# A change to a kernel

A Trainium2 kernel in raw Bass. Each change is traced through the code before it is run; then its result is given, and at the end why.

## The inputs

From the reference program:

~~~python
kernel_name = 'mk_gnn_preln_d2_gnn_r8_443d4d'
~~~

The reference program's inputs, by name, type and shape:

~~~text
x: float32 [6250, 256]
src: int32 [106250]
dst: int32 [106250]
edge_attr_4: float32 [106250, 4]
edge_attr_8: float32 [106250, 8]
node_vec1: float32 [6250, 1]
L0_gnn_sc_w0: float32 [64, 64]
L0_gnn_sc_w1: float32 [64, 64]
L0_gnn_lin1_w0: float32 [64, 64]
L0_gnn_lin1_w1: float32 [64, 64]
L0_gnn_fc_w1: float32 [8, 64]
L0_gnn_fc_w2: float32 [64, 256]
L0_gnn_lin2_w00: float32 [64, 64]
L0_gnn_lin2_w01: float32 [64, 64]
L0_gnn_lin2_w10: float32 [64, 64]
L0_gnn_lin2_w11: float32 [64, 64]
L1_gnn_W1: float32 [256, 256]
L1_gnn_att_src1: float32 [4, 64]
L1_gnn_att_dst1: float32 [4, 64]
L1_gnn_b1: float32 [256]
L1_gnn_W2: float32 [256, 256]
L1_gnn_att_src2: float32 [4, 64]
L1_gnn_att_dst2: float32 [4, 64]
L1_gnn_b2: float32 [256]
~~~

## The kernel

This version passes the check below. Parts that the changes do not touch are left out, as marked.

~~~python
import math
from contextlib import ExitStack
import concourse.bass as bass
from concourse import mybir
F32 = mybir.dt.float32
I32 = mybir.dt.int32
BF16 = mybir.dt.bfloat16
ALU = mybir.AluOpType
ACT = mybir.ActivationFunctionType
AX = mybir.AxisListType
P = 128
NODES, EDGES, FEAT = 6250, 106250, 256
MUL, HEADS, HID = 64, 4, 64
# ... lines 14 to 25 left out
SUMS = HEADS * HEAD
ROW = SUMS + HEADS
RING = 8
SCORED = 32
SCORED_GROUPS = SLOTS // SCORED
STEPS_IN = SCORED // 2
HALF = SCORED // 2
SELS = 4
PARTS = 3
# ... lines 35 to 51 left out
def blocks_of_pairs(nc, s, eng, engine):
    held = {}
    def block(pair):
        first = pair // 8 * 8
        if first not in held:
# ... lines 57 to 149 left out
        s.arena = sb("arena", [P, 2 * SCORED * ROW])
# ... lines 151 to 154 left out
        s.e8 = s.arena[:, 8192:8192 + 2 * P].rearrange("p (u e) -> p u e", u=2)
        s.h2 = s.arena[:, 8448:8448 + 4 * P].rearrange("p (q a e) -> p q a e", q=2, a=2)
# ... lines 157 to 159 left out
        s.w8 = sb("w8", [P, 8 * P])
        s.ps = ctx.enter_context(nc.psum_tensor("ps", [P, 8, 512], F32))
# ... lines 162 to 179 left out
def prepare(nc, s, a):
# ... lines 181 to 183 left out
    (g_sd, _), = s.swdge("got_ints", 1, [0])
    (g_e4, _), = s.swdge("got_floats", 1, [0])
# ... lines 186 to 189 left out
    wt, wz, hc_ok, t_ok, t_sb, mm_ok, mm_used, y_ok = (s.sem(n) for n in
# ... lines 191 to 197 left out
    def part(n, room="sums", dt=F32, shape=None):
        held = rooms[room]
        v = held[0][:, held[1]:held[1] + n]
        held[1] += n
        assert held[1] <= held[2]
        if dt is not F32:
            v = v.bitcast(dt)
        return v.rearrange(shape[0], **shape[1]) if shape else v
# ... lines 206 to 218 left out
    keep, d1, until, last = (part(SLOT_COLS, "sums", F32, by_e) for _ in range(4))
# ... lines 220 to 247 left out
    with nc.Block() as block:
        @block.sync
        def _(sp):
# ... lines 251 to 253 left out
            def rows(n):
# ... lines 255 to 257 left out
            sp.wait_ge(wz, 1)
            for h in range(2):
                for n, (half, name) in enumerate(((lo, "lin1_w1" if h else "lin1_w0"), (hi, "lin1_w1"),
                                                  (lo, "sc_w1" if h else "sc_w0"), (hi, "sc_w1"))):
                    sp.dma_start(w[half, h, n * MUL:(n + 1) * MUL], a[name]).then_inc(wt, 16)
# ... lines 263 to 288 left out
            def lines():
                sp.wait_ge(rep_ok, 1)
                by_kind = s.line_rows.rearrange("(c g) (t x) -> t c g x", g=P // SCORED, t=6)
                for n in range(6):
                    sp.dma_start(by_kind[n], base6[0:SLOT_CHUNKS, n, :].rearrange("c (g s) -> c g s", s=SCORED)).then_inc(put, 16)
# ... lines 294 to 305 left out
        def _(pool):
# ... lines 307 to 315 left out
            for dst, src, got in ((sd, a["sd_rows"], g_sd), (prev, a["prev_rows"], g_sd), (e4, a["ea4_rows"], g_e4)):
                for c in range(SLOT_CHUNKS):
                    pool.indirect_dma_start(out=dst[:, c, :], out_offset=None, in_=src,
                                            in_offset=bass.IndirectOffsetOnAxis(ap=t_slot[:, c:c + 1], axis=0)).then_inc(got, 16)
        @block.vector
        def _(dve):
            step = Chain(dve, dv)
            norm = Chain(dve, nv)
            scale = Chain(dve, ds_)
            v = nc.vector
            q8 = slice(0, SLOT_CHUNKS)
            def slots():
# ... lines 328 to 348 left out
                v.tensor_reduce(cnt, c3, AX.X, ALU.add).then_inc(q_ok, 1)
# ... lines 350 to 396 left out
            def lines():
# ... lines 398 to 410 left out
                v.memset(by_s(D)[:, :, SCORED - 1:SCORED], -BIG).then_inc(rep_ok, 1)
# ... lines 412 to 444 left out
            v.memset(s.wk[:, 0:512], 0.0).then_inc(wz, 1)
# ... lines 446 to 469 left out
        def _(pe):
# ... lines 471 to 500 left out
            pe.wait_ge(wt, 16 * 8)
# ... lines 502 to 510 left out
        def _(act):
# ... lines 512 to 514 left out
            def slots():
                for c in range(SLOT_CHUNKS):
# ... lines 517 to 519 left out
                    nc.scalar.activation(s.edge_x[:, :, c * P:(c + 1) * P],
                                         s.ps[:, 4 + c % 2, :].rearrange("p (q e) -> p q e", e=P), ACT.Copy).then_inc(ev, 1)
# ... lines 522 to 571 left out
def project(nc, s, src_of, src_ready, src_used, widths, t_ok, t_sb, mm_ok, mm_used, hT):
# ... lines 573 to 589 left out
    def copy_t(dve, k, u):
# ... lines 591 to 593 left out
        nc.vector.tensor_copy(hT[:, u, :, :].rearrange("p h n -> p (h n)"), s.ps[:, u, 0:FEAT]).then_inc(t_sb, 1)
    return pe_tile, copy_t
def pool_wait(pool, s, sem, value):
    pool.wait_ge(sem, value)
    if not isinstance(value, int):
        pool.sem_inc(s.passed)
def conv_edges(nc, s, a):
    wt, wz, idx_ok, pre_ok, h_ok, w_ok, msg_ok, sel_ok, agg_ok, zero_ok, z_ok = (s.sem(n) for n in
        ("weights", "weights_zero", "idx_ok", "pre_ok", "h_ok", "w_ok", "msg_ok", "sel_ok", "agg_ok", "zero_ok", "z_ok"))
    x_ok, v_ok = s.sem("x_ok"), s.sem("v_ok")
    got = s.swdge("ring", RING, [SLOTS // RING * 16] * RING)
# ... lines 605 to 614 stand in the diff
    vt = tail[:, RING * FEAT + 2 * P:RING * FEAT + 4 * P].rearrange("p (k f) -> p k f", k=2)[:, :, 0:MUL]
# ... lines 616 to 638 stand in the diff
        @block.gpsimd
        def _(pool):
            for g in range(GROUPS):
                u = g % 4
                pool.wait_ge(idx_ok, g + 1)
                for n in range(GROUP):
                    slot = g * GROUP + n
                    r = slot % RING
                    if n % 2 == 0 and slot >= RING:
                        pool.wait_ge(x_ok, (slot - RING) // 2 + 1)
                    pool.indirect_dma_start(out=ring[:, r, :], out_offset=None, in_=s.y_rows,
                                            in_offset=bass.IndirectOffsetOnAxis(ap=rows_of[:, u, n:n + 1], axis=0)).then_inc(got[r][0], 16)
        @block.scalar
        def _(act):
            def stage(g):
                u = g % 4
# ... lines 655 to 666 stand in the diff
                for k in range(2):
                    slot = 2 * pair + k
                    arrived, before = got[slot % RING]
                    act.wait_ge(arrived, (slot // RING + 1) * 16 + before)
                    x, o = ring[:, slot % RING, :], xs[:, pair % 3, k, :]
                    for c in range(1, 4):
                        nc.scalar.activation(o[:, 192 + 64 * c:640].rearrange("p (t f) -> p t f", f=MUL)[:, 0:4:3, :],
                                             x.rearrange("p (t f) -> p t f", f=MUL)[:, 0:c + 1:c, :], ACT.Copy, scale=s.edge_x[:, c, slot:slot + 1])
                    last = nc.scalar.activation(o[:, 0:256], x, ACT.Copy, scale=s.edge_x[:, 0, slot:slot + 1])
                last.then_inc(x_ok, 1)
# ... lines 677 to 709 stand in the diff
                if pair >= 3:
                    pe.wait_ge(z_ok, pair - 2)
# ... lines 712 to 734 stand in the diff
            iota2 = s.iota[:, :].unsqueeze(1).broadcast_to([P, 2, P])
            def select(pair):
                if pair >= 4:
                    dve.wait_ge(agg_ok, pair - 3)
                v.tensor_tensor(sel[:, pair % 4, :, :], iota2, s.dst_x[:, 2 * pair:2 * pair + 2].unsqueeze(2).broadcast_to([P, 2, P]),
                                ALU.is_equal).then_inc(sel_ok, 1)
            def messages(pair):
# ... lines 742 to 748 stand in the diff
                thrice = lambda lo: w[:, :, lo:lo + 64].unsqueeze(2).broadcast_to([P, 2, 3, MUL])
                v.tensor_tensor(three(m[:, :, 64:256]), thrice(192), three(x[:, :, 64:256]), ALU.mult)
# ... lines 751 to 755 left out
                v.tensor_tensor(both(m), w[:, :, 0:128].rearrange("p k (c f) -> p k c f", c=2), both(x[:, :, 0:512]), ALU.mult).then_inc(msg_ok, 1)
# ... lines 757 to 775 left out
def conv_out(nc, s, a):
    wt, wz, ld_ok, t_ok, t_sb, mm_ok, x_ok, dv, w_ok = (s.sem(n) for n in
# ... lines 778 to 787 left out
    with nc.Block() as block:
        @block.sync
        def _(sp):
            sp.wait_ge(wz, 1)
            for n, (name, o) in enumerate(parts):
                sp.dma_start(w[n % 2 * 64:n % 2 * 64 + 64, n // 2, o * MUL:(o + 1) * MUL], a[name]).then_inc(wt, 16)
            def tile(k, u):
                if not peeled(k, 2):
                    sp.wait_ge(x_ok, k - 1)
                sp.dma_start(res[:, u, :], s.res_rows[bass.ds(k * P, P), :]).then_inc(loaded[u], 16)
                if not peeled(k, 2):
                    keep(k - 2)
            def keep(k):
                sp.dma_start(s.res_rows[bass.ds(k * P, P), :], s.xr[:, bass.ds(k, 1), :].rearrange("p o f -> p (o f)")).then_inc(kept, 16)
# ... lines 802 to 807 left out
        def _(pe):
            pe.wait_ge(w_ok, 1)
# ... lines 810 to 825 left out
        def _(act):
            def tile(k, u):
                if not peeled(k, 2):
                    act.wait_ge(t_ok, k - 1)
                nc.scalar.activation(zb[:, u, :], s.z[:, bass.ds(k * 512, 512)], ACT.Copy).then_inc(zc, 1)
            run_tiles(act, BLOCKS, 2, tile)
        @block.vector
        def _(dve):
            v = nc.vector
            step = Chain(dve, dv)
            v.memset(s.wk[:, 0:1024], 0.0).then_inc(wz, 1)
            step(v.tensor_scalar(aout, s.acol[:, :], AGG_SCALE, None, ALU.mult))
            dve.wait_ge(wt, 16 * 8)
            v.tensor_scalar(w[64:128, 3, 0:MUL], w[64:128, 3, 0:MUL], 1.0 / math.sqrt(3.0), None, ALU.mult).then_inc(w_ok, 1)
# ... lines 840 to 855 left out
def gat_nodes(nc, s, a):
# ... lines 857 to 867 left out
    with nc.Block() as block:
        @block.sync
        def _(sp):
            w.load(sp)
            def store(k, u):
                sp.wait_ge(q["mm_used"], k + 1)
                sp.dma_start(s.h_rows[0][bass.ds(k * P, P), :], hrow[:, u, :]).then_inc(stored[u], 16)
# ... lines 875 to 890 left out
        def _(dve):
# ... lines 892 to 895 left out
            def evacuate(k, u):
# ... lines 897 to 903 left out
                v.tensor_copy(s.asd[:, bass.ds(k, 1), :].rearrange("p o h -> p (o h)"), ps[:, FEAT:FEAT + 8]).then_inc(q["mm_used"], 1)
            run_ahead(dve, BLOCKS, lambda k, u: copy_t(dve, k, u), evacuate)
class attention_weights:
# ... lines 907 to 912 left out
    def load(self, sp):
        q, a, nc = self.q, self.a, self.nc
        sp.dma_start(self.all[:, :, 0:FEAT], a["W" + self.name].rearrange("(h p) f -> p h f", p=P)).then_inc(q["wt"], 16)
        sp.wait_ge(q["att_z"], 1)
        with nc.allow_non_contiguous_dma(reason="512 words, once"):
            for n, kind in enumerate(("src", "dst")):
                for h in range(HEADS):
                    sp.dma_start(self.att[h % 2 * 64:h % 2 * 64 + 64, h // 2, n * 4 + h:n * 4 + h + 1],
                                 a[f"att_{kind}{self.name}"][h:h + 1, :].rearrange("o c -> c o")).then_inc(q["wt"], 16)
    def multiply(self, pe):
        q, s, nc = self.q, self.s, self.nc
        pe.wait_ge(q["wt"], 16 * 9)
# ... lines 925 to 934 left out
    def place(self, dve):
# ... lines 936 to 940 left out
        v.tensor_copy(self.all[:, :, FEAT:FEAT + 8], s.ps[:, 5, 0:16].rearrange("p (h f) -> p h f", h=2)).then_inc(q["prep_ok"], 1)
def gat_edges(nc, s, h_rows):
    idx_ok, parts_ok, hot_ok, look_ok, own_ok, asc_ok, tr_ok, scan_ok, max_ok, maxT_ok = (s.sem(n) for n in
# ... lines 944 to 946 left out
    abs_ok, sel_ok, msg_ok, agg_ok, z_ok, dv, up_ok = (s.sem(n) for n in
# ... lines 948 to 950 left out
    got = s.swdge("got_h", 2, [t * SCORED * 16 for t in turns])
    ring = s.big_ring
    o = [0]
    def part(n, dt=F32):
        v = s.aux[:, o[0]:o[0] + n]
        o[0] += n
        return v if dt is F32 else v.bitcast(dt)
    sel = part(SELS * 2 * P).rearrange("p (b k n) -> p b k n", b=SELS, k=2)
    away = part(2 * 2 * P).rearrange("p (b k n) -> p b k n", b=2, k=2)
    hot = part(HALF * P, BF16).rearrange("p (u e) -> p u e", u=2)
    lo_bc = part(HALF * P, BF16).rearrange("p (u e) -> p u e", u=2)
    seg = part(2 * 4 * P).rearrange("p (u t e) -> p u t e", u=2, t=4)
    parts = part(BLOCKS * 8 * PARTS // 2, BF16).rearrange("p (k q n) -> p k q n", q=PARTS, n=8)
# ... lines 964 to 972 stand in the diff
    factor = part(HEADS)
    lin = part(2 * 6 * SCORED).rearrange("p (u t n) -> p u t n", u=2, t=6)
    ends, lines, linesT = (part(2 * SCORED).rearrange("p (t n) -> p t n", t=2) for _ in range(3))
    chain_f, chain_b = (part(SCORED) for _ in range(2))
    prev, fresh = part(1), part(1)
    fall, f1, fe = (part(HEADS)[0:1, :] for _ in range(3))
    assert o[0] <= BLOCKS * FEAT
    heads = lambda t: t.rearrange("p (h s) -> p h s", h=HEADS)
# ... lines 981 to 988 stand in the diff
    with nc.Block() as block:
        @block.gpsimd
        def _(pool):
            def gather(g, u):
                pool_wait(pool, s, idx_ok, g + 1)
                for n in range(SCORED):
                    if n % 2 == 0 and not peeled(g, 2):
                        pool_wait(pool, s, agg_ok, (g - 2) * STEPS_IN + n // 2 + 1)
                    pool.indirect_dma_start(out=ring[:, u * SCORED + n, :], out_offset=None, in_=h_rows,
                                            in_offset=bass.IndirectOffsetOnAxis(ap=s.idx[:, u, n:n + 1], axis=0)).then_inc(got[u][0], 16)
            run_all(SCORED_GROUPS, 2, gather)
        @block.sync
        def _(sp):
            lo_lines = s.lo_rows.rearrange("(t k) e -> t (k e)", k=HALF)
            def load(g, u):
                for i in range(2):
                    if not (isinstance(g, int) and g == 0):
                        sp.wait_ge(hot_ok, (g - 1) * 2 + i + 1)
                    sp.dma_start(lo_bc[:, i, :], lo_lines[bass.ds(g * 2 + i, 1), :].broadcast_to([P, HALF * P])).then_inc(lo_in[i], 16)
                if not peeled(g, 2):
                    sp.wait_ge(max_ok, g - 1)
                for h in range(HEADS):
                    sp.dma_start(seg[h * SCORED:(h + 1) * SCORED, u, :, :].rearrange("p t e -> p (t e)"),
                                 s.seg_rows[bass.ds(g * SCORED, SCORED), :]).then_inc(seg_in[u], 16)
                if not peeled(g, 2):
                    sp.wait_ge(f1_ok, g - 1)
                sp.dma_start(lin[:, u, :, :].rearrange("p t n -> p (t n)"), s.line_rows[bass.ds(g, 1), :].broadcast_to([P, 6 * SCORED])).then_inc(lin_in[u], 16)
            run_all(SCORED_GROUPS, 2, load)
        @block.scalar
# ... lines 1018 to 1027 stand in the diff
                    act.wait_ge(fall_ok, g)
                nc.scalar.activation(heads(x3[:, 1, :]), ring[:, u * SCORED:(u + 1) * SCORED, SUMS:ROW].rearrange("p s h -> p h s"), ACT.Copy).then_inc(asc_ok, 1)
                if more:
                    stage(g + 2, u)
            def exps(g, u):
                act.wait_ge(diff_ok, g + 1)
                if not peeled(g, 2):
                    act.wait_ge(msg_ok, (g - 1) * STEPS_IN)
                nc.scalar.activation(ex[:, u, :], diff, ACT.Exp).then_inc(ex_ok, 1)
# ... lines 1037 to 1046 left out
            def select(g, q):
                pair = g * STEPS_IN + q
                act.wait_ge(abs_ok, pair + 1)
                if not (isinstance(g, int) and g == 0 and q < SELS):
                    act.wait_ge(agg_ok, pair - SELS + 1)
                nc.scalar.activation(sel[:, q % SELS, :, :].rearrange("p k n -> p (k n)"),
                                     away[:, q % 2, :, :].rearrange("p k n -> p (k n)"), ACT.Relu, scale=-1.0, bias=1.0).then_inc(sel_ok, 1)
            def ahead(g, q, n):
                return (g, q + n) if q + n < STEPS_IN else (g + 1, q + n - STEPS_IN)
            def group(g, u, final=False, more=True):
                for q in range(STEPS_IN):
                    if not (final and q + 4 >= STEPS_IN):
                        distance(*ahead(g, q, 4))
                    if not (final and q + 3 >= STEPS_IN):
                        select(*ahead(g, q, 3))
# ... lines 1062 to 1069 stand in the diff
            stage(0, 0)
            stage(1, 1)
            for q in range(4):
# ... lines 1073 to 1079 stand in the diff
            run_all(last_group - 2, 2, group)
            group(last_group - 2, (last_group - 2) % 2, more=True)
            group(last_group - 1, (last_group - 1) % 2, more=False)
            group(last_group, last_group % 2, final=True)
        @block.tensor
        def _(pe):
            t = nc.tensor
            block_of = blocks_of_pairs(nc, s, pe, mybir.EngineType.PE)
            pe.wait_ge(parts_ok, 1)
            def look_up(g, u, q):
                pair = g * STEPS_IN + q
# ... lines 1091 to 1104 stand in the diff
                if not (isinstance(g, int) and g == 0):
                    pe.wait_ge(scan_ok, g)
                t.transpose(scT, x3[:, 1, :], s.ident[:, :]).then_inc(tr_ok, 1)
            def maxima(g):
                pe.wait_ge(max_ok, g + 1)
                if not (isinstance(g, int) and g == 0):
                    pe.wait_ge(fall_ok, g)
                t.transpose(max_ps, seg_max, s.ident[:, :])
                t.transpose(row_ps, linesT[:, 0, 0:1], s.ident[:, :]).then_inc(maxT_ok, 1)
            def scale(g):
                pe.wait_ge(f1_ok, g + 1)
                pe.wait_ge(sel_ok, g * STEPS_IN + 1)
                t.matmul(scale_ps, sel[0:1, 0, 0, :], f1, start=True, stop=True).then_inc(scale_ok, 1)
            def collect(g, u, q):
                pair = g * STEPS_IN + q
                pe.wait_ge(msg_ok, pair + 1)
                pe.wait_ge(sel_ok, pair + 1)
                if not (isinstance(g, int) and g == 0 and q < 4):
                    pe.wait_ge(z_ok, g * ADDS + 1 + q - 3 if q >= 4 else (g - 1) * ADDS + 1 + q - 3 + STEPS_IN)
# ... lines 1124 to 1145 left out
        def _(dve):
# ... lines 1147 to 1149 left out
            chain = Chain(dve, dv, CHAINED)
            def one_hot(g, i):
                dve.wait_ge(lo_in[i], g * 16 + 16)
# ... lines 1153 to 1158 stand in the diff
                dve.wait_ge(tr_ok, g + 1)
                v.tensor_tensor_scan(run_f[:, ::-1], seg[:, u, 0, :], scT, -BIG, ALU.add, ALU.max).then_inc(scan_ok, 1)
                dve.wait_ge(scan_ok, g + 1)
                chain(v.tensor_tensor_scan(run_b[:, ::-1], seg[:, u, 1, ::-1], run_f, -BIG, ALU.add, ALU.max))
            def carry(g, u):
                A, B, C, D, E = (lin[:, u, n, :] for n in range(5))
                first, back = ends[:, 0, :], ends[:, 1, :]
# ... lines 1166 to 1168 left out
                chain(v.transpose(ends, runs[:, :, 0:SCORED]))
                v.tensor_tensor(first[:, 0:1], first[:, 0:1], fresh, ALU.max)
                chain(v.tensor_tensor_scan(chain_b[:, ::-1], B[:, ::-1], back[:, ::-1], -BIG, ALU.add, ALU.max))
                v.tensor_tensor(lines[:, 1, 0:SCORED - 1], chain_b[:, 1:SCORED], D[:, 0:SCORED - 1], ALU.add)
                chain(v.tensor_tensor_scan(chain_f, A, first, -BIG, ALU.add, ALU.max))
                v.tensor_copy(prev, chain_f[:, SCORED - 1:SCORED])
                chain(v.tensor_tensor(lines[:, 0, 1:SCORED], chain_f[:, 0:SCORED - 1], C[:, 1:SCORED], ALU.add))
                if not (isinstance(g, int) and g == 0):
                    dve.wait_ge(maxT_ok, g)
                chain(v.transpose(linesT, lines))
            def maxima(g, u):
                chain(v.scalar_tensor_tensor(seg_m, seg[:, u, 2, :], linesT[:, 0, 0:1], run_b, ALU.add, ALU.max))
# ... lines 1181 to 1187 stand in the diff
                flat = w3.rearrange("p t n -> p (t n)")
                chain(v.scalar_tensor_tensor(flat, flat, 0.2, flat, ALU.mult, ALU.max))
                if not (isinstance(g, int) and g == 0):
                    dve.wait_ge(ex_ok, g)
                v.tensor_tensor(diff, w3[:, 1, :], w3[:, 0, :], ALU.subtract).then_inc(diff_ok, 1)
                v.tensor_tensor(rise, w3[:, 0, :], w3[:, 2, :], ALU.subtract)
                chain(v.tensor_tensor(fall, at0(row_ps), at0(x3[0:1, 2, :]), ALU.max))
                ends = s.last_x[:, bass.ds(g * SCORED, SCORED)].unsqueeze(1).broadcast_to([P, HEADS, SCORED])
                v.tensor_tensor(ring[:, u * SCORED:(u + 1) * SCORED, SUMS:ROW].rearrange("p s h -> p h s"), heads(rise), ends, ALU.mult).then_inc(tail_ok, 1)
                chain(v.tensor_tensor(fall, fall, at0(ad[0:1, :]), ALU.add))
# ... lines 1198 to 1200 left out
            def fallen(g, u):
                dve.wait_ge(f_ok, g + 1)
                v.scalar_tensor_tensor(f1, fe, -1.0, lin[0:1, u, 5, 0:1].broadcast_to([1, HEADS]), ALU.add, ALU.mult).then_inc(f1_ok, 1)
            def rescale(g):
                block = block_of(g * STEPS_IN)
                dve.wait_ge(scale_ok, g + 1)
                v.tensor_scalar(factor, scale_ps, 1.0, None, ALU.add).then_inc(factor_ok, 1)
# ... lines 1208 to 1211 left out
                v.tensor_tensor(dst, dst, factor.unsqueeze(2).broadcast_to([P, HEADS, HEAD]), ALU.mult).then_inc(z_ok, 1)
            def message(g, u, q):
# ... lines 1214 to 1217 left out
                rows = ring[:, r:r + 2, 0:SUMS].rearrange("p k (h f) -> p k h f", h=HEADS)
                e = heads(ex[:, u, :])[:, :, 2 * q:2 * q + 2].rearrange("p h k -> p k h").unsqueeze(3).broadcast_to([P, 2, HEADS, HEAD])
                v.tensor_tensor(rows, rows, e, ALU.mult).then_inc(msg_ok, 1)
# ... lines 1221 to 1227 left out
            def group(g, u, final=False):
                for q in range(STEPS_IN):
                    if q + 2 < STEPS_IN:
                        message(g, u, q + 2)
                    elif not final:
                        message(g + 1, 1 - u, q + 2 - STEPS_IN)
                    if q == 0:
                        if not (isinstance(g, int) and g == 0):
                            add(g - 1, STEPS_IN - 1)
                        rescale(g)
                    else:
                        add(g, q - 1)
                    if not final:
# ... lines 1241 to 1246 stand in the diff
            step(v.tensor_copy(wide, parts[:, :, 0, :]))
            step(v.tensor_tensor(rest, s.asd[:, :, :], wide, ALU.subtract))
            step(v.tensor_copy(parts[:, :, 1, :], rest))
# ... lines 1250 to 1253 left out
                one_hot(0, i)
            v.memset(prev, -BIG)
# ... lines 1256 to 1261 stand in the diff
                message(0, 0, q)
            run_all(last_group, 2, group)
            group(last_group, last_group % 2, True)
            add(last_group, STEPS_IN - 1)
def own_shares(nc, s, exp_ok, sums_ok, room):
    own, share, rec = (room[:, n * BLOCKS * HEADS:(n + 1) * BLOCKS * HEADS].rearrange("p (k h) -> p k h", h=HEADS) for n in range(3))
    sums = s.sums.rearrange("p (k f) -> p k f", f=ROW)
    total = sums[:, :, 0:SUMS].rearrange("p k (h f) -> p k h f", h=HEADS)[:, :, :, HID]
    def on_act(act):
        nc.scalar.activation(own, sums[:, :, SUMS:ROW], ACT.Exp, scale=-1.0).then_inc(exp_ok, 1)
# ... lines 1272 to 1279 left out
def gat_between(nc, s, a):
# ... lines 1281 to 1285 left out
    def part(n, room="arena"):
        held = rooms[room]
        held[1] += n
        return held[0][:, held[1] - n:held[1]]
# ... lines 1290 to 1295 left out
    ps = s.ps
# ... lines 1297 to 1300 left out
    with nc.Block() as block:
        @block.sync
        def _(sp):
            w.load(sp)
            sp.dma_start(s.bias[:, :], a["b1"].rearrange("(o n) -> o n", o=1).broadcast_to([P, FEAT])).then_inc(q["bias_ok"], 16)
            def load(k, u):
                if not peeled(k, B):
                    sp.wait_ge(q["own_t"], k - B + 1)
                sp.dma_start(hself[:, u, :], s.h_rows[0][bass.ds(k * P, P), :]).then_inc(loaded[u], 16)
            def store(k, u):
                sp.wait_ge(q["mm_used"], k + 1)
                sp.dma_start(s.h_rows[1][bass.ds(k * P, P), :], hrow[:, u, :]).then_inc(stored[u], 16)
# ... lines 1313 to 1316 left out
        def _(pool):
            pool.wait_ge(q["bias_ok"], 16)
            pool.wait_ge(q["shared"], 3)
            def own(k, u):
                pool.wait_ge(loaded[u], (k - u) * (16 // B) + 16)
                if not peeled(k, B):
                    pool.wait_ge(q["x_ok"], k - B + 1)
                pool.tensor_tensor(by_head(t[:, u, :]), feats(hself[:, u, :]), wide(share, k), ALU.mult).then_inc(q["own_t"], 1)
# ... lines 1325 to 1329 left out
        def _(act):
            own_act(act)
            def negative(k, u):
                act.wait_ge(q["x_ok"], k + 1)
                nc.scalar.activation(neg[:, u, :], x[:, u, :], ACT.Relu, scale=-1.0).then_inc(q["neg_ok"], 1)
            def exp(k, u):
# ... lines 1336 to 1338 left out
                nc.scalar.activation(e[:, u, :], neg[:, u, :], ACT.Exp, scale=-1.0).then_inc(q["exp_ok"], 1)
            def copy_t(k, u):
# ... lines 1341 to 1343 left out
                nc.scalar.activation(hT[:, u, :, :].rearrange("p h n -> p (h n)"), ps[:, u % 4, 0:FEAT], ACT.Copy).then_inc(q["tr_sb"], 1)
            def evacuate(k, u):
# ... lines 1346 to 1351 left out
                nc.scalar.activation(s.asd[:, bass.ds(k, 1), :].rearrange("p o h -> p (o h)"), ps[:, 4 + u % 4, FEAT:FEAT + 8], ACT.Copy).then_inc(q["mm_used"], 1)
# ... lines 1353 to 1393 left out
def gat_out(nc, s, a, out):
# ... lines 1395 to 1399 left out
    def part(n):
        v = s.arena[:, o[0]:o[0] + n]
        o[0] += n
        return v
# ... lines 1404 to 1411 left out
    with nc.Block() as block:
        @block.sync
        def _(sp):
            sp.dma_start(s.bias[:, :], a["b2"].rearrange("(o n) -> o n", o=1).broadcast_to([P, FEAT])).then_inc(q["bias_ok"], 16)
            def load(k, u):
                if not peeled(k, B):
                    sp.wait_ge(q["own_t"], k - B + 1)
                sp.dma_start(hself[:, u, :], s.h_rows[1][bass.ds(k * P, P), :]).then_inc(loaded[u], 16)
            def residual(k, u):
                if not peeled(k, B):
                    sp.wait_ge(q["out_ok"], k - B + 1)
                sp.dma_start(res[:, u, :], s.res_rows[bass.ds(k * P, P), :]).then_inc(res_in[u], 16)
            run_stages(sp, BLOCKS, B, [load, lambda k, u: None, residual])
        @block.gpsimd
        def _(pool):
            pool.wait_ge(q["bias_ok"], 16)
            pool.wait_ge(q["shared"], 3)
            def own(k, u):
                pool.wait_ge(loaded[u], (k - u) * (16 // B) + 16)
                if not peeled(k, B):
                    pool.wait_ge(q["x_ok"], k - B + 1)
                pool.tensor_tensor(by_head(t[:, u, :]), feats(hself[:, u, :]), wide(share, k), ALU.mult).then_inc(q["own_t"], 1)
# ... lines 1434 to 1438 left out
        def _(act):
            own_act(act)
            act.wait_ge(q["shared"], 3)
            def divide(k, u):
# ... lines 1443 to 1445 left out
                for h in range(HEADS):
                    last = nc.scalar.activation(x[:, u, h * HID:(h + 1) * HID], sums[:, h, 0:HID], ACT.Copy,
                                                scale=rec[:, bass.ds(k, 1), h:h + 1].rearrange("p o h -> p (o h)"))
                last.then_inc(q["x_mul"], 1)
            def negative(k, u):
                act.wait_ge(q["x_ok"], k + 1)
                nc.scalar.activation(neg[:, u, :], x[:, u, :], ACT.Relu, scale=-1.0).then_inc(q["neg_ok"], 1)
            def exp(k, u):
# ... lines 1454 to 1456 left out
                nc.scalar.activation(e[:, u, :], neg[:, u, :], ACT.Exp, scale=-1.0).then_inc(q["exp_ok"], 1)
            def store(k, u):
                act.wait_ge(q["out_ok"], k + 1)
                n = min(P, NODES - k * P) if isinstance(k, int) else P
                act.dma_start(out[bass.ds(k * P, n), :], row[0:n, u, :]).then_inc(stored[u], 16)
# ... lines 1462 to 1482 left out
def kernel(**inputs):
# ... lines 1484 to 1488 left out
    def rows(x, count, fill):
# ... lines 1490 to 1520 left out
~~~

## The check

Each version is built for the chip and then run in the instruction-level simulator with its race detector on. The run must end, and the outputs must be finite and agree with the reference within bounds. A version can fail by a data race, a semaphore race, a deadlock, NaN or inf, wrong values, a read of memory that it has not written, or a refusal by the build. The simulator fills memory that was never written with NaN and refuses most reads of bytes that still belong to an earlier tile.

## Change 1, to the kernel above

~~~diff
--- before.py
+++ after.py
@@ -605,10 +605,10 @@
     got8 = [s.sem("got8") for _ in range(2)]
     PAIRED = SLOTS // 2
     QUADS = PAIRED // 2
+    OCTETS = PAIRED // 4
     msg = s.arena[:, 0:4096].rearrange("p (b k f) -> p b k f", b=4, k=2)
     xs = s.arena[:, 4096:7936].rearrange("p (b k f) -> p b k f", b=3, k=2)
     sel = s.arena[:, 7936:8960].rearrange("p (b k n) -> p b k n", b=4, k=2)
-    h2 = s.arena[:, 8960:9472].rearrange("p (q a e) -> p q a e", q=2, a=2)
     tail = s.arena[:, 9472 + 4 * SLOT_COLS:2 * SCORED * ROW]
     ring = tail[:, 0:RING * FEAT].rearrange("p (r f) -> p r f", f=FEAT)
     e8 = tail[:, RING * FEAT:RING * FEAT + 2 * P].rearrange("p (u e) -> p u e", u=2)
@@ -616,23 +616,26 @@
     rows_of = s.idx[:, :, :].rearrange("p u n -> p (u n)").rearrange("p (u n) -> p u n", n=GROUP)
     w8 = s.w8[:, :].rearrange("p (q m) -> p q m", q=8)
     ps = s.ps
-    w2 = tail[:, RING * FEAT + 4 * P:RING * FEAT + 8 * P]
-    pre = lambda quad: ps[:, quad % 2, 0:256]
-    layer2 = lambda pair: ps[:, 2 + pair % 3, :].rearrange("p (k f) -> p k f", k=2)
+    w2 = tail[:, RING * FEAT + 4 * P:RING * FEAT + 6 * P]
+    h2 = [s.arena[:, 8960:9472], tail[:, RING * FEAT + 6 * P:RING * FEAT + 10 * P]]
+    hidden = lambda pair: h2[pair // 4 % 2][:, pair % 4 * P:(pair % 4 + 1) * P]
+    pre = ps[:, 0, :]
+    halves = lambda quad: ps[:, 1 + quad % 2 * 2:3 + quad % 2 * 2, :]
+    layer2 = lambda pair: halves(pair // 2)[:, :, pair % 2 * FEAT:(pair % 2 + 1) * FEAT]
     collected = lambda pair: ps[:, 5 + pair % 3, :]
     with nc.Block() as block:
         @block.sync
         def _(sp):
-            sp.wait_ge(wz, 2)
+            sp.wait_ge(wz, 1)
             for n in range(GROUP):
                 sp.dma_start(w8[8 * n:8 * n + 8, n // 2, n % 2 * 64:n % 2 * 64 + 64], a["fc_w1"]).then_inc(wt, 16)
             for h in range(2):
-                sp.dma_start(w2[h * 64:(h + 1) * 64, h * FEAT:(h + 1) * FEAT], a["fc_w2"]).then_inc(wt, 16)
+                sp.dma_start(w2[h * 64:(h + 1) * 64, :], a["fc_w2"]).then_inc(wt, 16)
             for pair in range(PAIRED):
                 g, u = pair // 8, pair // 8 % 2
                 block = sp.value_load(s.blk[0:1, 2 * pair:2 * pair + 1], min_val=max(0, pair - PAIRS + 1), max_val=min(pair, BLOCKS - 1))
                 if pair % 8 == 0 and g >= 2:
-                    sp.wait_ge(pre_ok, (g - 1) * 4)
+                    sp.wait_ge(pre_ok, (g - 1) * 2)
                     sp.wait_ge(got8[u], g // 2 * 128)
                 row = pair % 8 * 16
                 sp.dma_start(e8[row:row + 16, u, :], a["ea8_rows"][bass.ds((pair - block) * 16, 16), :]).then_inc(got8[u], 16)
@@ -655,12 +658,11 @@
                 if g >= 4:
                     act.wait_ge(got[RING - 1][0], ((g - 3) * GROUP // RING) * 16 + got[RING - 1][1])
                 nc.scalar.activation(rows_of[:, u, :], s.src_x[:, bass.ds(g * GROUP, GROUP)], ACT.Copy).then_inc(idx_ok, 1)
-            def silu(quad):
-                act.wait_ge(pre_ok, quad + 1)
-                if quad >= 2:
-                    act.wait_ge(w_ok, 2 * (quad - 1))
-                nc.scalar.activation(h2[:, quad % 2, :, :].rearrange("p a e -> p (a e)"), pre(quad), ACT.Silu,
-                                     scale=1.0 / math.sqrt(8.0)).then_inc(h_ok, 1)
+            def silu(octet):
+                act.wait_ge(pre_ok, octet + 1)
+                if octet >= 2:
+                    act.wait_ge(w_ok, 2 * (octet - 1))
+                nc.scalar.activation(h2[octet % 2], pre, ACT.Silu, scale=1.0 / math.sqrt(8.0)).then_inc(h_ok, 1)
             def scaled(pair):
                 if pair >= 3:
                     act.wait_ge(msg_ok, pair - 2)
@@ -677,33 +679,33 @@
             for g in range(3):
                 stage(g)
             silu(0)
-            silu(1)
             for pair in range(PAIRED):
-                quad = (pair - 3) // 2 + 2
-                if pair >= 3 and pair % 2 and quad < QUADS:
-                    silu(quad)
+                if pair % 4 == 0 and pair // 4 + 1 < OCTETS:
+                    silu(pair // 4 + 1)
                 if pair % 8 == 1 and pair // 8 + 3 < GROUPS:
                     stage(pair // 8 + 3)
                 scaled(pair)
         @block.tensor
         def _(pe):
             pe.wait_ge(wt, 16 * (GROUP + 2))
-            def first(quad):
-                g, q = quad // 4, quad % 4
-                u = g % 2
-                if q == 0:
+            def first(octet):
+                g, u = octet // 2, octet // 2 % 2
+                if octet % 2 == 0:
                     pe.wait_ge(got8[u], (g // 2 + 1) * 128)
+                if octet >= 1:
+                    pe.wait_ge(h_ok, octet)
+                for n in range(4):
+                    last = nc.tensor.matmul(pre[:, n * P:(n + 1) * P], w8[:, octet % 2 * 4 + n, :], e8[:, u, :], start=True, stop=True)
+                last.then_inc(pre_ok, 1)
+            def second(quad):
+                pe.wait_ge(h_ok, quad // 2 + 1)
                 if quad >= 2:
-                    pe.wait_ge(h_ok, quad - 1)
-                for b in range(2):
-                    last = nc.tensor.matmul(pre(quad)[:, b * P:(b + 1) * P], w8[:, 2 * q + b, :], e8[:, u, :], start=True, stop=True)
-                last.then_inc(pre_ok, 1)
-            def second(pair):
-                quad = pair // 2
-                pe.wait_ge(h_ok, quad + 1)
-                if pair >= 3:
-                    pe.wait_ge(msg_ok, pair - 2)
-                nc.tensor.matmul(ps[:, 2 + pair % 3, :], h2[:, quad % 2, pair % 2, :], w2, start=True, stop=True).then_inc(w_ok, 1)
+                    pe.wait_ge(msg_ok, 2 * quad - 2)
+                for pair in (2 * quad, 2 * quad + 1):
+                    for k in range(2):
+                        rows = slice(k * 64, (k + 1) * 64)
+                        last = nc.tensor.matmul(layer2(pair)[:, k, :], hidden(pair)[rows, :], w2[rows, :], start=True, stop=True)
+                last.then_inc(w_ok, 1)
             def collect(pair):
                 pe.wait_ge(msg_ok, pair + 1)
                 pe.wait_ge(sel_ok, pair + 1)
@@ -712,23 +714,21 @@
                 for k in range(2):
                     last = nc.tensor.matmul(collected(pair), sel[:, pair % 4, k, :], msg[:, pair % 4, k, :], start=(k == 0), stop=(k == 1))
                 last.then_inc(agg_ok, 1)
-            for quad in range(4):
-                first(quad)
-                if quad < 2:
-                    second(2 * quad)
-                    if quad < 1:
-                        second(1)
+            first(0)
+            for quad in range(2):
+                second(quad)
+            first(1)
+            first(2)
             for pair in range(PAIRED):
-                if pair % 2 == 0 and pair // 2 + 4 < QUADS:
-                    first(pair // 2 + 4)
-                if pair + 3 < PAIRED:
-                    second(pair + 3)
+                if pair % 4 == 3 and (pair + 9) // 4 < OCTETS:
+                    first((pair + 9) // 4)
+                if pair % 2 and (pair + 3) // 2 < QUADS:
+                    second((pair + 3) // 2)
                 collect(pair)
         @block.vector
         def _(dve):
             v = nc.vector
             v.memset(s.w8[:, :], 0.0).then_inc(wz, 1)
-            v.memset(w2, 0.0).then_inc(wz, 1)
             v.memset(s.z[:, 0:BLOCKS * 512], 0.0).then_inc(zero_ok, 1)
             dve.wait_ge(zero_ok, 1)
             block_of = blocks_of_pairs(nc, s, dve, mybir.EngineType.DVE)
@@ -742,7 +742,7 @@
                 dve.wait_ge(x_ok, pair + 1)
                 x, w, m = xs[:, pair % 3, :, :], layer2(pair), msg[:, pair % 4, :, :]
                 v.tensor_tensor(vt, x[:, :, 448:512], x[:, :, 512:576], ALU.add).then_inc(v_ok, 1)
-                dve.wait_ge(w_ok, pair + 1)
+                dve.wait_ge(w_ok, pair // 2 + 1)
                 if pair >= 4:
                     dve.wait_ge(agg_ok, pair - 3)
                 three = lambda t: t.rearrange("p k (c f) -> p k c f", c=3)
@@ -964,9 +964,10 @@
     parts_flat = parts.rearrange("p k q n -> p (k q n)")
     rest = part(BLOCKS * 8).rearrange("p (k n) -> p k n", n=8)
     wide = part(BLOCKS * 8).rearrange("p (k n) -> p k n", n=8)
-    x3 = part(3 * P).rearrange("p (t n) -> p t n", t=3)
+    x4 = part(4 * P).rearrange("p (t n) -> p t n", t=4)
+    x3, ad, looked_up = x4[:, 0:3, :], x4[:, 3, :], x4[:, 2:4, :].rearrange("p t (h s) -> p (t h) s", s=SCORED)
     w3 = part(3 * P).rearrange("p (t n) -> p t n", t=3)
-    ad, seg_m, seg_max, diff, rise = (part(P) for _ in range(5))
+    seg_m, seg_max, diff, rise = (part(P) for _ in range(4))
     runs = part(2 * P).rearrange("p (t n) -> p t n", t=2)
     run_f, run_b = runs[:, 0, :], runs[:, 1, :]
     ex = part(2 * P).rearrange("p (u n) -> p u n", u=2)
@@ -981,8 +982,9 @@
     at0 = lambda t: heads(t)[:, :, 0]
     ps = s.ps
     bank = [0, 1, 6, 7]
-    looked = ps[:, 2, 0:256].rearrange("p (q s) -> p q s", s=SCORED)
-    scT, scale_ps, max_ps, row_ps = ps[:, 3, 0:P], ps[:, 4, 0:HEADS], ps[:, 5, 0:P], ps[0:1, 5, P:2 * P]
+    WIDE = 8 * PARTS
+    looked = [ps[:, b, 0:HALF * WIDE] for b in (2, 4)]
+    scT, scale_ps, max_ps, row_ps = ps[:, 3, 0:P], ps[:, 3, P:P + HEADS], ps[:, 5, 0:P], ps[0:1, 5, P:2 * P]
     ADDS = STEPS_IN + 1
     CHAINED = 13
     last_group = SCORED_GROUPS - 1
@@ -1018,10 +1020,6 @@
         def _(act):
             def stage(g, u):
                 nc.scalar.activation(s.idx[:, u, :], s.src_x[:, bass.ds(g * SCORED, SCORED)], ACT.Copy).then_inc(idx_ok, 1)
-            def own(g, u):
-                act.wait_ge(look_ok, (g + 1) * STEPS_IN)
-                nc.scalar.activation(x3[:, 2, :], ps[:, 2, 0:P], ACT.Copy)
-                nc.scalar.activation(ad, ps[:, 2, P:2 * P], ACT.Copy).then_inc(own_ok, 1)
             def source(g, u, more):
                 act.wait_ge(got[u][0], ((g - u) * 8 + 16) * SCORED + got[u][1])
                 if not (isinstance(g, int) and g == 0):
@@ -1062,8 +1060,6 @@
                     if not final:
                         if q == 7:
                             source(g + 1, 1 - u, more)
-                        if q == 10:
-                            own(g + 1, 1 - u)
                         if q == 13:
                             exps(g + 1, 1 - u)
                             falls(g + 1, 1 - u)
@@ -1073,7 +1069,6 @@
                 distance(0, q)
                 if q:
                     select(0, q - 1)
-            own(0, 0)
             source(0, 0, True)
             exps(0, 0)
             falls(0, 0)
@@ -1091,14 +1086,12 @@
                 i = q // (HALF // 2)
                 block = block_of(pair)
                 pe.wait_ge(hot_ok, g * 2 + i + 1)
-                if q == 0 and not (isinstance(g, int) and g == 0):
-                    pe.wait_ge(own_ok, g)
+                if q % (HALF // 2) == 0 and g > 0:
+                    pe.wait_ge(own_ok, (g - 1) * 2 + i + 1)
                 for k in range(2):
-                    n = 2 * q + k
-                    e = n % HALF * P
-                    for w in range(PARTS):
-                        last = t.matmul(looked[:, :, n], hot[:, i, e:e + P], parts_flat[:, bass.ds(block * (8 * PARTS) + 8 * w, 8)],
-                                        start=(w == 0), stop=(w == PARTS - 1), skip_group_check=True)
+                    n = (2 * q + k) % HALF
+                    last = t.matmul(looked[i][:, n * WIDE:(n + 1) * WIDE], hot[:, i, n * P:(n + 1) * P],
+                                    parts_flat[:, bass.ds(block * WIDE, WIDE)], start=True, stop=True)
                 last.then_inc(look_ok, 1)
             def source(g):
                 pe.wait_ge(asc_ok, g + 1)
@@ -1153,6 +1146,10 @@
                 if not (isinstance(g, int) and g == 0):
                     dve.wait_ge(look_ok, (g - 1) * STEPS_IN + (i + 1) * (STEPS_IN // 2))
                 v.tensor_scalar(hot[:, i, :], lo_bc[:, i, :], s.p_f[:, :], None, ALU.is_equal).then_inc(hot_ok, 1)
+            def own(g, i):
+                dve.wait_ge(look_ok, g * STEPS_IN + (i + 1) * (STEPS_IN // 2))
+                found = looked[i].rearrange("p (s w n) -> p n s w", w=PARTS, n=8)
+                v.tensor_reduce(looked_up[:, :, i * HALF:(i + 1) * HALF], found, AX.X, ALU.add).then_inc(own_ok, 1)
             def scans(g, u):
                 chain.begin(g)
                 dve.wait_ge(seg_in[u], (g - u) * 32 + 64)
@@ -1181,7 +1178,7 @@
                 v.scalar_tensor_tensor(seg_max, seg[:, u, 3, :], linesT[:, 1, 0:1], seg_m, ALU.add, ALU.max).then_inc(max_ok, 1)
             def edges(g, u):
                 dve.wait_ge(maxT_ok, g + 1)
-                dve.wait_ge(own_ok, g + 1)
+                dve.wait_ge(own_ok, 2 * g + 2)
                 dve.wait_ge(asc_ok, g + 1)
                 chain(v.tensor_tensor(x3[:, 0, :], max_ps, x3[:, 2, :], ALU.max))
                 chain(v.tensor_tensor(w3, x3, ad.unsqueeze(1).broadcast_to([P, 3, P]), ALU.add))
@@ -1241,6 +1238,8 @@
                         n = {0: 0, 2: 1}.get(q)
                         if n is not None:
                             one_hot(g + 1, n)
+                        if q in (7, 10):
+                            own(g + 1, 0 if q == 7 else 1)
                         for piece in {9: (scans, carry, maxima), 12: (edges,), 14: (fallen,)}.get(q, ()):
                             piece(g + 1, 1 - u)
             step(v.tensor_copy(parts[:, :, 0, :], s.asd[:, :, :]))
@@ -1256,6 +1255,8 @@
             v.memset(lines[:, 1, SCORED - 1:SCORED], -BIG)
             v.memset(s.sums, 0.0).then_inc(zero_ok, 1)
             dve.wait_ge(zero_ok, 1)
+            for i in range(2):
+                own(0, i)
             for piece in (scans, carry, maxima, edges, fallen):
                 piece(0, 0)
             for q in range(2):
~~~

### Trace

1. Hunks in order.
- conv_edges names: adds `OCTETS`. `h2` becomes two 512-word halves, one at arena 8960:9472 and one in `tail`. `w2` shrinks to 2P words. `pre` is bank 0, `halves` is banks 1-2 or 3-4, and `collected` stays on banks 5-7.
- sync: `wz` wait 2 to 1, `w2` filled by two DMAs, `pre_ok` wait `(g - 1) * 2`.
- scalar: `silu(octet)` and its placement.
- tensor: `first(octet)`, `second(quad)` with 64-row matmuls, and a new schedule.
- vector: `w2` memset gone, `w_ok` wait `pair // 2 + 1`.
- gat_edges names: `x4`, `looked_up`, `looked` on banks 2 and 4, `scale_ps` moved to bank 3.
- gat_edges work: ACT `own` removed, DVE `own(g, i)` added, 24-column look-ups, `own_ok` now counts two per group.

2. Space in `tail`. The highest word is RING*FEAT + 10P = 2048 + 1280 = 3328; before it was 3072. The definitions of HEAD and SLOT_COLS are left out. If HEAD = 65 (`total` indexes column HID = 64), then ROW = 264 and the arena has 16896 words. 9472 + 4*896 = 13056 leaves 3840, and even SLOT_COLS = 1024 leaves exactly 3328. Inside `tail`, e8 is +0..2P, vt +2P..4P, w2 +4P..6P and h2[1] +6P..10P, all disjoint.

3. Is any byte of `w2` read unwritten? The DMAs write `w2[h * 64:(h + 1) * 64, :]` for h = 0 and 1, so all 128 partitions and 256 columns. The wait is still `wt, 16 * (GROUP + 2)`, for 16 + 2 DMAs. The removed memset took one `wz` increment, and the wait is now 1, met by the w8 memset. Closed.

4. Layer values. For octet 3, n = 2, pair = 14 and pair % 8 = 6; the code uses w8 index 1*4 + 2 = 6. Output columns are 256:384, and `hidden(14)` takes h2[1] columns 2P:3P, the same place. Rows 0:64 hold slot k = 0 and rows 64:128 hold k = 1. The old version zero-padded w2 block-diagonally; the new one multiplies 64 rows by 64 rows into `layer2(pair)[:, k, :]`. The products are the same.

5. Do the two row tiles meet in one bank? The Trainium skill's PSUM page warns that different row tiles may not write one bank together. For quad 0, k = 0 goes to bank 1 and k = 1 to bank 2, for both pairs. Within bank 1 both writes use row tile 0, at columns 0:256 and then 256:512. `start=True` on the second clears bits, not data, and nothing accumulates. One increment on the last matmul covers all four because matmuls complete in program order. Closed.

6. Reuse of the layer-2 banks. `second(q)` waits `msg_ok, 2 * quad - 2`. For q = 2 that is 2, so messages 0 and 1 (quad 0) are finished. For q = 9 it is 16, so messages 14 and 15 (quad 7) are finished. DVE `messages(4)` waits w_ok 3, which is `second(2)`. PE writes one bank pair while DVE reads the other.

7. Reuse of `pre` and `h2`. `first(o)` waits h_ok o, so silu(o-1) has read bank 0. `silu(o)` waits w_ok 2(o-1), so quads up to 2o-3, the last of octet o-2, have been read. `second(q)` waits h_ok q//2 + 1. For e8, group g = 2 waits pre_ok 2, octets 0 and 1, exactly the readers of buffer 0.

8. Can conv deadlock? Start: first(0), silu(0), second(0), second(1), first(1) on h_ok 1. Then first(2) needs h_ok 2, which is silu(1) at ACT pair 0, needing only pre_ok 2. At PE pair 1, `second(2)` needs messages 0 and 1, whose w_ok is 1. At PE pair 3, `first(3)` needs silu(2), reached after `scaled(3)`, which needs msg_ok 1; silu(2) needs pre_ok 3 and w_ok 2, both issued.
General case: PE at pair 4o-9 issues first(o) and needs silu(o-1), which follows scaled(4o-9) needing msg_ok 4o-11. Message 4o-12 needs second(2o-6), issued at PE pair 4o-15, and silu(o-1) needs second(2o-5) from pair 4o-13. Both precede. The DVE loop order is left out, but `second(q)` comes after collect(2q-4) and needs no message later than 2q-3, so it adds no backward edge against in-order messages.
Tail: the guards `< OCTETS` and `< QUADS` cover each index once, since PAIRED is a multiple of 4.

9. gat_edges shapes. `HALF * WIDE` = 16*24 = 384 fp32, inside a bank of 512. Columns (s, w, n) match `parts` ordered q then n. `found` is [P, 8, 16, 3], reduced over X to [P, 8, 16], and `looked_up[:, :, i*16:...]` is [P, 8, 16]. In x4, t has stride 128 = 4*32, so (t h) merges, and indices 0-3 land in x3[:, 2], 4-7 in `ad`, as the old copies did. The reduce reads PSUM with one input and writes fp32 in SBUF, which VectorE may do. Every matmul is a complete start/stop group.

10. `g > 0` in look_up: could g be a register value? The body of `run_all` is left out. Its calls pass no engine, unlike `run_tiles(act, ...)` and `run_stages(sp, ...)`, and `block_of(pair)` caches under `pair // 8 * 8`. That points to Python integers, so the test is an ordinary one. A residual doubt stays.

11. Look-up banks. `look_up(g, 0)` rewrites bank 2 after own_ok (g-1)*2 + 1, and q = 8 rewrites bank 4 after (g-1)*2 + 2. DVE emits own(g,0) then own(g,1). For g = 1 the values are 1 and 2. While own(g, 0) reads bank 2, PE writes bank 4. `edges` waits own_ok 2g+2 before reading x3[:, 2] and ad. The overwrite of those by own(g+1) follows edges(g), whose reads of them all go through `chain`, which waits for each one's increment.

12. Bank 3 now holds both `scT` and `scale_ps`. Can PE write one while DVE reads the other? `scale(g)` waits f1_ok g+1, incremented in `fallen(g)`, after `scans(g)` on DVE: ordered. In the other direction, source(g+1) must follow the DVE read in `rescale(g)`. It waits asc_ok g+2, from ACT `source(g + 1...)` at q == 7, issued after select(g, 10) waited agg_ok 16g+7. That is collect(g, 6), which waited z_ok 17g+4. The rescale(g) increment is number 17g+1, after add(g-1, 15). So rescale(g) has finished. For g = 0 the count is z_ok 4 against rescale's 1. Closed; bank 4 has no leftover scale user.

13. Deadlock by DVE `own`. Prologue: formerly ACT waited look_ok 16 before source(0), and PE source(0) waits on asc_ok, so the unchanged PE prologue must issue all sixteen look-ups first. They need only hot_ok and parts_ok, both from before own(0, i). In the loop, own(g+1, 0) at q = 7 needs eight look-ups with messages up to 9 available, and own(g+1, 1) at q = 10 needs sixteen with messages up to 12. The PE schedule is left out. The old edges at q = 12 already needed all sixteen plus the maxima transposes after them. A late placement is possible but not shown.

14. Weighing. Every printed wait count matches its new producers. The riskiest access is the shared bank 3, closed by collect's z_ok wait reaching source(g+1) through agg_ok and asc_ok. Remaining doubts are the unseen PE look-up placement, the integer nature of g and the tail size. The forecast is a pass.

Verdict before the run: it passes the check (chance of passing: 84 in 100).

### Result

The version passed the check. It also gave the right result on a Trainium2 chip.

## Why change 1 passed

A near version failed with a data race:

~~~text
PsumBankConflict: PSUM bank conflict (core 0): Activation READ(ps) and the earlier PE WRITE(ps) both use PSUM bank 0, partitions 0-31, and nothing orders them: the earlier instruction is PE instruction #272 and engine Activation is only synchronized with PE instructions through #270.
Prior Instruction I-20418 :  PE Matmult out=[dt.float32@ps_set+384:[[4096, 128], [1, 128]]] in=[dt.float32@arena_set+15616:[[16896, 128], [1, 128]], dt.float32@w8_set+896:[[1024, 128], [1, 128]]] start_tensor_calc=True stop_tensor_calc=True tile_size=(128, 128) tile_position=(0, 0)  update:S[pre_ok_1]++1
[cut]
~~~

From that version to this one (the hunks that bear on the fault; 13 others are left out):

~~~diff
--- before.py
+++ after.py
@@ -618,5 +618,7 @@
     ps = s.ps
     w2 = tail[:, RING * FEAT + 4 * P:RING * FEAT + 6 * P]
-    pre = lambda quad: ps[:, 0, quad % 2 * 256:quad % 2 * 256 + 256]
+    h2 = [s.arena[:, 8960:9472], tail[:, RING * FEAT + 6 * P:RING * FEAT + 10 * P]]
+    hidden = lambda pair: h2[pair // 4 % 2][:, pair % 4 * P:(pair % 4 + 1) * P]
+    pre = ps[:, 0, :]
     halves = lambda quad: ps[:, 1 + quad % 2 * 2:3 + quad % 2 * 2, :]
     layer2 = lambda pair: halves(pair // 2)[:, :, pair % 2 * FEAT:(pair % 2 + 1) * FEAT]
@@ -657,10 +659,9 @@
                     act.wait_ge(got[RING - 1][0], ((g - 3) * GROUP // RING) * 16 + got[RING - 1][1])
                 nc.scalar.activation(rows_of[:, u, :], s.src_x[:, bass.ds(g * GROUP, GROUP)], ACT.Copy).then_inc(idx_ok, 1)
-            def silu(quad):
-                act.wait_ge(pre_ok, quad + 1)
-                if quad >= 2:
-                    act.wait_ge(w_ok, quad - 1)
-                nc.scalar.activation(h2[:, quad % 2, :, :].rearrange("p a e -> p (a e)"), pre(quad), ACT.Silu,
-                                     scale=1.0 / math.sqrt(8.0)).then_inc(h_ok, 1)
+            def silu(octet):
+                act.wait_ge(pre_ok, octet + 1)
+                if octet >= 2:
+                    act.wait_ge(w_ok, 2 * (octet - 1))
+                nc.scalar.activation(h2[octet % 2], pre, ACT.Silu, scale=1.0 / math.sqrt(8.0)).then_inc(h_ok, 1)
             def scaled(pair):
                 if pair >= 3:
@@ -690,22 +689,21 @@
         def _(pe):
             pe.wait_ge(wt, 16 * (GROUP + 2))
-            def first(quad):
-                g, q = quad // 4, quad % 4
-                u = g % 2
-                if q == 0:
+            def first(octet):
+                g, u = octet // 2, octet // 2 % 2
+                if octet % 2 == 0:
                     pe.wait_ge(got8[u], (g // 2 + 1) * 128)
-                if quad >= 2:
-                    pe.wait_ge(h_ok, quad - 1)
-                for b in range(2):
-                    last = nc.tensor.matmul(pre(quad)[:, b * P:(b + 1) * P], w8[:, 2 * q + b, :], e8[:, u, :], start=True, stop=True)
+                if octet >= 1:
+                    pe.wait_ge(h_ok, octet)
+                for n in range(4):
+                    last = nc.tensor.matmul(pre[:, n * P:(n + 1) * P], w8[:, octet % 2 * 4 + n, :], e8[:, u, :], start=True, stop=True)
                 last.then_inc(pre_ok, 1)
             def second(quad):
-                pe.wait_ge(h_ok, quad + 1)
+                pe.wait_ge(h_ok, quad // 2 + 1)
                 if quad >= 2:
                     pe.wait_ge(msg_ok, 2 * quad - 2)
-                for a in range(2):
+                for pair in (2 * quad, 2 * quad + 1):
                     for k in range(2):
                         rows = slice(k * 64, (k + 1) * 64)
-                        last = nc.tensor.matmul(halves(quad)[:, k, a * FEAT:(a + 1) * FEAT], h2[rows, quad % 2, a, :], w2[rows, :], start=True, stop=True)
+                        last = nc.tensor.matmul(layer2(pair)[:, k, :], hidden(pair)[rows, :], w2[rows, :], start=True, stop=True)
                 last.then_inc(w_ok, 1)
             def collect(pair):
@@ -717,12 +715,13 @@
                     last = nc.tensor.matmul(collected(pair), sel[:, pair % 4, k, :], msg[:, pair % 4, k, :], start=(k == 0), stop=(k == 1))
                 last.then_inc(agg_ok, 1)
-            for quad in range(4):
-                first(quad)
-                if quad < 2:
-                    second(quad)
+            first(0)
+            for quad in range(2):
+                second(quad)
+            first(1)
+            first(2)
             for pair in range(PAIRED):
-                if pair % 2 == 0 and pair // 2 + 4 < QUADS:
-                    first(pair // 2 + 4)
-                if pair % 2 and pair + 3 < PAIRED:
+                if pair % 4 == 3 and (pair + 9) // 4 < OCTETS:
+                    first((pair + 9) // 4)
+                if pair % 2 and (pair + 3) // 2 < QUADS:
                     second((pair + 3) // 2)
                 collect(pair)
~~~

The easiest place to break is bank 0, where PE writes the first-layer products and ACT reads them. In the passing version `first(octet)` waits `pe.wait_ge(h_ok, octet)`, so silu(octet-1) has finished reading, and `silu` waits `pre_ok, octet + 1`. With one bank and one octet in flight, writes and reads alternate.

The near version kept two quads in halves of that bank, `pre = lambda quad: ps[:, 0, quad % 2 * 256:...]`, with the two-deep wait `h_ok, quad - 1`. Its prologue could issue first(3) once silu(1) was done, while silu(2) waited only for pre_ok 3 and w_ok 1. The message fits this: the write is at ps+384 (odd quad, b = 1) from w8+896, index 7 = 2*3+1, so q = 3. ACT is synchronized through #270; first(3) is two matmuls, so #270 is likely the last of first(2), and the read is likely silu(2). The columns differ, but the bank is shared.

The deciding rule is the Trainium skill's PSUM page: guard by bank and quadrant, not by address. The message enforces the same. The starting kernel used two waits deep safely, because `ps[:, quad % 2, 0:256]` put the quads in separate banks. The near version was not run on a chip; the page says such a pair raises a collision error there when the two accesses happen at the same time.

The trace in hindsight. The forecast was right. One assumed number in step 2 does not hold. The message puts `e8` at arena word 15616, which for quad 3 (u = 0) is RING * FEAT = 2048 words into `tail`. So `tail` starts at 13568 and SLOT_COLS is 1024, not 896. `tail` then has exactly the 3328 words that the change uses, the step's tight case, with nothing to spare. Step 7 decided the bank 0 question: `first(o)` waits h_ok o, so silu(o-1) has read it. It did not say that a one-bank `pre` needs this depth. Step 12's chain recounts: agg_ok 16g+7, z_ok 17g+4, against rescale's 17g+1.

Steps 2, 8, 10 and 13 rested partly on left-out lines. The message prints an arena row of 16896 words, which agrees with step 2; the pass settles that `tail` fits, that `g > 0` builds, and that the unseen PE placement of the look-ups does not deadlock. The chip run gave the right result, which proves no ordering by itself.

To carry over. When a double buffer moves from two PSUM banks into halves of one, or becomes one full-bank buffer, recount the writer's wait: it must cover the latest read of that bank by the other engine, not only the read of the same columns.
